# Node update: a wider software pipeline across all five engines, with the stages regrouped

A Trainium2 kernel in raw Bass, reviewed for correctness before it was run.

## The reference

~~~python
import numpy as np
import jax
import jax.numpy as jnp
def _softmax(x, axis=-1):
    return jax.nn.softmax(x, axis=axis)
def _gelu(x):
    return jax.nn.gelu(x, approximate=True)
def _silu(x):
    return jax.nn.silu(x)
def _sigmoid(x):
    return jax.nn.sigmoid(x)
def _layernorm(x, axis=-1, eps=1e-05):
    m = jnp.mean(x, axis=axis, keepdims=True)
    v = jnp.var(x, axis=axis, keepdims=True)
    return (x - m) / jnp.sqrt(v + eps)
def _scatter_add(tgt, idx, src, axis=0):
    return tgt.at[idx].add(src)
def _segment_sum(src, seg, n):
    return jax.ops.segment_sum(src, seg, n)
kernel_name = 'mk_gnn_resnorm_d2_gnn_r8_122367'
def setup_inputs(seed: int=0):
    np.random.seed(seed)
    _w = jnp.asarray
    def _rec_inputs():
        import jax
        import jax.numpy as jnp
        _gk = jax.random.key(seed)
        x = -0.0003713 + 1 * jax.random.normal(jax.random.fold_in(_gk, 1), (12500, 128), jnp.float32)
        _s = jax.random.randint(jax.random.fold_in(_gk, 2), (200000,), 0, 12500, jnp.int32)
        _d = jax.random.randint(jax.random.fold_in(_gk, 3), (200000,), 0, 12500, jnp.int32)
        _loop = jnp.arange(12500, dtype=jnp.int32)
        src = jnp.concatenate([_s, _d, _loop])
        dst = jnp.concatenate([_d, _s, _loop])
        _o = jnp.argsort(dst, stable=True)
        src = src[_o]
        dst = dst[_o]
        edge_attr_32 = jax.random.uniform(jax.random.fold_in(_gk, 11), (412500, 32), jnp.float32, 0.0, 1)
        edge_weight = jax.random.uniform(jax.random.fold_in(_gk, 13), (412500,), jnp.float32, 0.0, 0.999999)
        return (x, src, dst, edge_attr_32, edge_weight)
    x, src, dst, edge_attr_32, edge_weight = _rec_inputs()
    def _L0_gnn_setup():
        import jax, jax.numpy as jnp
        import numpy as np
        LOG2 = float(np.log(2.0))
        def ssp(v):
            return jax.nn.softplus(v) - jnp.asarray(LOG2, v.dtype)
        key = jax.random.key(seed)
        ks = jax.random.split(key, 16)
        N, B, F, R, P = (12500, 128, 64, 32, 200000)
        inp = {'x': jax.random.normal(ks[0], (N, B), jnp.float32), 'f_ij': jax.random.uniform(ks[1], (P, R), jnp.float32), 'rcut_ij': jax.random.uniform(ks[2], (P,), jnp.float32), 'pairlist': jax.random.randint(ks[3], (2, P), 0, N, jnp.int64), 'w_in': jax.random.normal(ks[4], (B, F), jnp.float32) * (1.0 / np.sqrt(B)), 'b_in': jnp.zeros((F,), jnp.float32), 'w_f1': jax.random.normal(ks[5], (R, F), jnp.float32) * (1.0 / np.sqrt(R)), 'b_f1': jnp.zeros((F,), jnp.float32), 'w_f2': jax.random.normal(ks[6], (F, F), jnp.float32) * (1.0 / np.sqrt(F)), 'b_f2': jnp.zeros((F,), jnp.float32), 'w_o1': jax.random.normal(ks[7], (F, B), jnp.float32) * (1.0 / np.sqrt(F)), 'b_o1': jnp.zeros((B,), jnp.float32), 'w_o2': jax.random.normal(ks[8], (B, B), jnp.float32) * (1.0 / np.sqrt(B)), 'b_o2': jnp.zeros((B,), jnp.float32)}
        return inp
    _L0_gnn_all = _L0_gnn_setup()
    _L0_gnn_in = {k: v for k, v in _L0_gnn_all.items() if k in ('w_in', 'b_in', 'w_f1', 'b_f1', 'w_f2', 'b_f2', 'w_o1', 'b_o1', 'w_o2', 'b_o2')}
    del _L0_gnn_all
    def _L1_gnn_setup():
        import jax, jax.numpy as jnp
        import numpy as np
        N_NODES = 12500
        N_EDGES = 400000
        D_IN = 128
        D_OUT = 128
        BN_EPS = 1e-05
        key = jax.random.key(seed)
        k1, k2, k3, k4 = jax.random.split(key, 4)
        x = jax.random.normal(k1, (N_NODES, D_IN), dtype=jnp.float32)
        edge_index = jax.random.randint(k2, (2, N_EDGES), 0, N_NODES, dtype=jnp.int64)
        W = jax.random.normal(k3, (D_IN, D_OUT), dtype=jnp.float32) / np.sqrt(D_IN)
        b = jnp.zeros((D_OUT,), dtype=jnp.float32)
        gamma = jnp.ones((D_OUT,), dtype=jnp.float32)
        beta = jnp.zeros((D_OUT,), dtype=jnp.float32)
        return {'x': x, 'edge_index': edge_index, 'W': W, 'b': b, 'gamma': gamma, 'beta': beta}
    _L1_gnn_all = _L1_gnn_setup()
    _L1_gnn_in = {k: v for k, v in _L1_gnn_all.items() if k in ('W', 'b', 'gamma', 'beta')}
    del _L1_gnn_all
    return {'x': x, 'src': src, 'dst': dst, 'edge_attr_32': edge_attr_32, 'edge_weight': edge_weight, 'L0_gnn_w_in': _L0_gnn_in['w_in'], 'L0_gnn_b_in': _L0_gnn_in['b_in'], 'L0_gnn_w_f1': _L0_gnn_in['w_f1'], 'L0_gnn_b_f1': _L0_gnn_in['b_f1'], 'L0_gnn_w_f2': _L0_gnn_in['w_f2'], 'L0_gnn_b_f2': _L0_gnn_in['b_f2'], 'L0_gnn_w_o1': _L0_gnn_in['w_o1'], 'L0_gnn_b_o1': _L0_gnn_in['b_o1'], 'L0_gnn_w_o2': _L0_gnn_in['w_o2'], 'L0_gnn_b_o2': _L0_gnn_in['b_o2'], 'L1_gnn_W': _L1_gnn_in['W'], 'L1_gnn_b': _L1_gnn_in['b'], 'L1_gnn_gamma': _L1_gnn_in['gamma'], 'L1_gnn_beta': _L1_gnn_in['beta']}
def reference(x, src, dst, edge_attr_32, edge_weight, L0_gnn_w_in, L0_gnn_b_in, L0_gnn_w_f1, L0_gnn_b_f1, L0_gnn_w_f2, L0_gnn_b_f2, L0_gnn_w_o1, L0_gnn_b_o1, L0_gnn_w_o2, L0_gnn_b_o2, L1_gnn_W, L1_gnn_b, L1_gnn_gamma, L1_gnn_beta):
    import jax
    import jax.numpy as jnp
    def _L0_gnn_ref(x, f_ij, rcut_ij, pairlist, w_in, b_in, w_f1, b_f1, w_f2, b_f2, w_o1, b_o1, w_o2, b_o2):
        import jax, jax.numpy as jnp
        import numpy as np
        LOG2 = float(np.log(2.0))
        def ssp(v):
            return jax.nn.softplus(v) - jnp.asarray(LOG2, v.dtype)
        n_atoms = x.shape[0]
        h = x @ w_in + b_in
        Wij = ssp(f_ij @ w_f1 + b_f1) @ w_f2 + b_f2
        Wij = Wij * rcut_ij[:, None]
        idx_i, idx_j = (pairlist[0], pairlist[1])
        x_ij = h[idx_j] * Wij
        agg = jax.ops.segment_sum(x_ij, idx_i, num_segments=n_atoms)
        out = ssp(agg @ w_o1 + b_o1) @ w_o2 + b_o2
        return out
    def _L1_gnn_ref(x, edge_index, W, b, gamma, beta):
        import jax, jax.numpy as jnp
        import numpy as np
        N_NODES = 12500
        N_EDGES = 400000
        D_IN = 128
        D_OUT = 128
        BN_EPS = 1e-05
        N = x.shape[0]
        xw = x @ W
        loop = jnp.arange(N, dtype=edge_index.dtype)
        src = jnp.concatenate([edge_index[0], loop])
        dst = jnp.concatenate([edge_index[1], loop])
        deg = jax.ops.segment_sum(jnp.ones_like(dst, dtype=xw.dtype), dst, num_segments=N)
        dinv = jnp.where(deg > 0, jax.lax.rsqrt(deg), 0.0)
        norm = dinv[src] * dinv[dst]
        msg = xw[src] * norm[:, None]
        out = jax.ops.segment_sum(msg, dst, num_segments=N) + b
        mean = jnp.mean(out, axis=0)
        var = jnp.mean((out - mean) ** 2, axis=0)
        out = (out - mean) * jax.lax.rsqrt(var + BN_EPS) * gamma + beta
        return jax.nn.relu(out)
    edge_index = jnp.stack([src, dst])
    x = _layernorm(x + _L0_gnn_ref(x, edge_attr_32, edge_weight, edge_index, L0_gnn_w_in, L0_gnn_b_in, L0_gnn_w_f1, L0_gnn_b_f1, L0_gnn_w_f2, L0_gnn_b_f2, L0_gnn_w_o1, L0_gnn_b_o1, L0_gnn_w_o2, L0_gnn_b_o2), axis=-1)
    x = _layernorm(x + _L1_gnn_ref(x, edge_index, L1_gnn_W, L1_gnn_b, L1_gnn_gamma, L1_gnn_beta), axis=-1)
    return x
_drawn_inputs = setup_inputs
def setup_inputs(seed=0):
    import zlib
    import numpy as np
    out = dict(_drawn_inputs(seed))
    spreads = {'L0_gnn_b_in': (0.0, 0.1),
     'L0_gnn_b_f1': (0.0, 0.1),
     'L0_gnn_b_f2': (0.0, 0.1),
     'L0_gnn_b_o1': (0.0, 0.1),
     'L0_gnn_b_o2': (0.0, 0.1),
     'L1_gnn_b': (0.0, 0.1),
     'L1_gnn_gamma': (1.0, 0.2),
     'L1_gnn_beta': (0.0, 0.1)}
    factors = {}
    for name, (base, spread) in spreads.items():
        noise = np.random.default_rng([zlib.crc32(name.encode()), seed]).standard_normal(out[name].shape)
        drawn = base * np.exp(spread * noise) if base else spread * noise
        out[name] = jnp.asarray(drawn.astype(out[name].dtype))
    for name, factor in factors.items():
        out[name] = (out[name] * factor).astype(out[name].dtype)
    return out
~~~

## The kernel before

This version passed the check below.

Parts that the change does not touch are left out, as marked.

~~~python
from contextlib import ExitStack
import concourse.bass as bass
from concourse import mybir
F32 = mybir.dt.float32
BF16 = mybir.dt.bfloat16
I32 = mybir.dt.int32
U32 = mybir.dt.uint32
F16 = mybir.dt.float16
ALU = mybir.AluOpType
ACT = mybir.ActivationFunctionType
AX = mybir.AxisListType
P = 128
N, E = 12500, 412500
D, F, R = 128, 64, 32
J = 8
GE = J * P
G = -(-E // GE)
SEEN = G * GE - E
GC = -(-G // P)
GPAD = 416
PAD_NODE = N
TRASH = N + 1
NT = 99 * P
K = 4
NP, NC = 125, 100
B = 4
NB = NC // B
BW = B * NP
LN_EPS = BN_EPS = 1e-5
ZERO_COLS = 1056
ZEROED = 48
BIG = 33082
WORK = 11808
HI = -(-(N + 1) // P)
HALF = HI // 2
CHUNK = 512
TILES = CHUNK // P
SLOTS = 20
GB = 3
CB = GB * GE // CHUNK
NBT = 57
DENSE = NBT * GB
KP = 4
NPG = G - DENSE
FIRST = ((-10, 9), (-6, 7), (0, 7), (2, 8))
SIDE = SLOTS // 2
SHIFT = 512 - HALF
def ready(g, depth):
    return g + 1 + depth
def free(g):
    return g + 1
def over(eng, n, body):
    with eng.Fori(0, n // 2) as i:
        body(2 * i, 0, i)
        body(2 * i + 1, 1, i)
    if n % 2:
        body(n - 1, 0, n // 2)
def pipelined(eng, n, first, step, last):
    first(0, 0, 0)
    with eng.Fori(0, n // 2) as i:
        step(2 * i, 0, i)
        step(2 * i + 1, 1, i)
    last(n - 1, 0, n // 2)
def staged(eng, n, stage):
    def near(g):
        return [(k, k % 2, k // 2) if 0 <= k < n else None for k in (g - 1, g, g + 1)]
    stage(*near(-1))
    stage(*near(0))
    with eng.Fori(0, (n - 3) // 2) as i:
        for g in (1, 2):
            stage(*[(2 * i + k, k % 2, i + k // 2) for k in (g - 1, g, g + 1)])
    for g in (n - 2, n - 1, n):
        stage(*near(g))
INPUTS = {"x": "x", "src": "src", "dst": "dst", "edge_attr": "edge_attr_32", "edge_weight": "edge_weight",
          "w_in": "L0_gnn_w_in", "b_in": "L0_gnn_b_in", "w_f1": "L0_gnn_w_f1", "b_f1": "L0_gnn_b_f1",
          "w_f2": "L0_gnn_w_f2", "b_f2": "L0_gnn_b_f2", "w_o1": "L0_gnn_w_o1", "b_o1": "L0_gnn_b_o1",
          "w_o2": "L0_gnn_w_o2", "b_o2": "L0_gnn_b_o2", "W": "L1_gnn_W", "b": "L1_gnn_b",
          "gamma": "L1_gnn_gamma", "beta": "L1_gnn_beta"}
class Memory:
    def __init__(self, nc, ctx):
        def sb(name, shape, dt=F32):
            return ctx.enter_context(nc.sbuf_tensor(name, shape, dt))
        self.h_tab = nc.dram_tensor("h_tab", [NT, F], F32)
        self.h_parts = nc.dram_tensor("h_parts", [NT, 3 * F], BF16)
        self.y_tab = nc.dram_tensor("y_tab", [NT, D], F32)
        self.y_parts = nc.dram_tensor("y_parts", [NT, 3 * D], BF16)
        self.x1_tab = nc.dram_tensor("x1_tab", [N, D], F32)
        self.agg_tab = [nc.dram_tensor(f"agg_tab{k}", [NT, F], F32) for k in range(K)]
        self.out_tab = [nc.dram_tensor(f"out_tab{k}", [NT, D], F32) for k in range(K)]
        self.src_hl = nc.dram_tensor("src_hl", [GC * P, 2, GE], BF16)
        self.dst_hl = nc.dram_tensor("dst_hl", [GC * P, 2, GE], BF16)
        self.deg_tab = nc.dram_tensor("deg_tab", [2, NT], F32)
        self.dinv_tab = nc.dram_tensor("dinv_tab", [N], F32)
# ... lines 94 to 98 left out
        self.ones = sb("ones", [1, P])
        self.half = sb("half", [P, 1])
        self.base_i = sb("base_i", [1, G + 1], I32)
        self.flag_i = sb("flag_i", [1, 1], I32)
        self.gbb = sb("gbb", [D, 3])
        self.big = sb("big", [P, BIG])
        self.ps = ctx.enter_context(nc.psum_tensor("ps", [P, 8, 512], F32))
# ... lines 106 to 108 left out
        self.work = self.big[:, 16128:16128 + WORK]
        at = 16128 + WORK
        def view(parts, width):
            nonlocal at
# ... lines 113 to 154 left out
        self.agg_added = [ctx.enter_context(nc.semaphore(f"agg_added{k}")) for k in range(K)]
        self.out_added = [ctx.enter_context(nc.semaphore(f"out_added{k}")) for k in range(K)]
def zero_table(eng, table, width, zeros, done):
    flat = table.rearrange("(p r) d -> p (r d)", p=P)
    per = NT * width // P // 3
# ... lines 160 to 167 left out
def setup_stages(nc, m, io):
# ... lines 169 to 203 left out
    with ExitStack() as ctx:
        def sem(name):
            sems.append(nc.alloc_semaphore(name="setup_" + name))
# ... lines 207 to 225 left out
        NW = 13
        hp_rows = m.h_parts[0:N, :].rearrange("(p c) d -> p (c d)", p=NP)
        @block.sync
        def _(sp):
            for name in ("src", "dst"):
                a, t = given[name], ig[name]
                sp.wait_ge(s_pad, 1 if name == "src" else 2)
                full = G // P
                sp.dma_start(t.rearrange("p (c e) -> p c e", c=GC)[:, 0:full, :],
# ... lines 235 to 249 left out
        def _(act):
# ... lines 251 to 262 left out
            act.dma_start(b2_f, io["b_f2"].rearrange("(o d) -> o d", o=1).to_broadcast([3, F])).then_inc(s_b2in, 16)
            act.dma_start(m.bo1_s[:, :], io["b_o1"].rearrange("(p o) -> p o", o=1)).then_inc(s_w, 16)
            act.dma_start(m.bo2_s[:, :], io["b_o2"].rearrange("(o d) -> o d", o=1).to_broadcast([NP, D])).then_inc(s_w, 16)
            for t, v in enumerate((io["b"], io["gamma"], io["beta"])):
# ... lines 267 to 277 left out
            def take_x(q, s):
                nc.scalar.copy(xb[s], m.xs_flat[:, bass.ds(q * (B * D), B * D)]).then_inc(s_xb, 1)
            def stage(before, here, after):
                if here and not (isinstance(here[0], int) and here[0] + 2 >= NB):
                    act.wait_ge(s_xT, ready(here[0], 0))
                    take_x(here[0] + 2, here[1])
                if before:
                    q, s, _ = before
                    act.wait_ge(s_split, 2 * q + 3)
                    nc.scalar.copy(hp[s][:, :, 1, :], h_rest).then_inc(s_mid, 1)
                if after:
                    q, s, _ = after
                    act.wait_ge(s_xT, ready(q, 0))
                    act.wait_ge(s_h, free(q))
                    nc.scalar.copy(xT[s], psT[s]).then_inc(s_xTc, 1)
                if here:
                    q, s, turn = here
                    act.wait_ge(s_h, ready(q, 2))
                    act.wait_ge(s_hst[s], 32 * turn + 32)
                    nc.scalar.copy(hb[s], psH[s]).then_inc(s_hb, 1)
                    nc.scalar.copy(hp[s][:, :, 0, :], psH[s].rearrange("p (t f) -> p t f", t=B)).then_inc(s_hb, 1)
                if before:
                    q, s, turn = before
# ... lines 301 to 350 left out
        def _(pe):
# ... lines 352 to 377 left out
            pe.sem_inc(s_h, 2)
            def turn_x(q, s):
                pe.wait_ge(s_xb, ready(q, 0))
                pe.wait_ge(s_xTc, free(q))
# ... lines 382 to 385 left out
            def products(q, s):
# ... lines 387 to 392 left out
                mm.then_inc(s_h, 1)
            def stage(before, here, after):
                if after:
                    turn_x(*after[:2])
# ... lines 397 to 505 left out
def filter_layer(nc, m, io):
    ps, work = m.ps, m.work
    def slots(at, width, n=2):
        return [work[:, at + width * s:at + width * s + width] for s in range(n)]
    attr = slots(0, J * R)
# ... lines 511 to 537 left out
    NHI = NT // P
# ... lines 539 to 548 left out
    with ExitStack() as ctx:
        def sem(name):
            return ctx.enter_context(nc.semaphore(name))
# ... lines 552 to 570 left out
        def load_edges(sp, g, s, turn, windows, last=False):
            at = E - GE if last else g * GE
            sp.dma_start(attr[s], io["edge_attr"][bass.ds(at, GE), :].rearrange("(p j) r -> p (j r)", p=P)).then_inc(edges_in[s], 16)
            sp.dma_start(srow[s], m.src_hl[bass.ds(g, 1), :, :].rearrange("o t e -> (o t) e")).then_inc(edges_in[s], 16)
            if windows:
                sp.dma_start(drow[s], m.dst_hl[bass.ds(g, 1), :, :].rearrange("o t e -> (o t) e")).then_inc(edges_in[s], 16)
        def load_window(sp, g, s, turn, windows, last=False):
            at = E - GE if last else g * GE
            sp.dma_start(weight[s], io["edge_weight"][bass.ds(at, GE)].rearrange("(p j) -> p j", p=P)).then_inc(window_in[s], 16)
            if windows:
                base = sp.value_load(m.base_i[0:1, bass.ds(g, 1)], min_val=0, max_val=N)
# ... lines 582 to 619 left out
        def pe_hidden(pe, g, s, turn, windows):
            pe.wait_ge(edges_in[s], 16 * (3 if windows else 2) * (turn + 1))
            pe.wait_ge(ln_made, free(g))
            for q in range(2):
                t = pe.transpose(ps_attr[:, P * q:P * q + P], attr[s][:, P * q:P * q + P], m.ident[:, :])
# ... lines 625 to 628 left out
            for q in range(4):
                mm = pe.matmul(ps_hid[:, P * q:P * q + P], m.w1_s[:, q % 2, :], attrT[:, P * (q // 2):P * (q // 2) + P],
                               start=True, stop=True)
            mm.then_inc(hid_made, 1)
        def pe_src(pe, g, s):
            pe.wait_ge(same_done, free(g))
# ... lines 635 to 641 left out
        def pe_filter(pe, g, s):
            pe.wait_ge(hid_done, ready(g, 1))
            pe.wait_ge(weighed_done, free(g))
            pe.matmul(ps_filt, m.ones3[:, :], m.b2_s[:, :], start=True, stop=False, skip_group_check=True)
# ... lines 646 to 649 left out
        def pe_rows(pe, g, s, turn, windows):
            pe.wait_ge(window_in[s], 16 * (2 if windows else 1) * (turn + 1))
            if windows:
                pe.wait_ge(pick_done, 2 * g + 3)
# ... lines 654 to 678 left out
        def tensor_way(pe, windows):
            def stage(before, here, after):
                if after:
                    pe_hidden(pe, *after, windows)
# ... lines 683 to 709 left out
        def act_stage(act, before, here, after):
            if after:
                g = after[0]
                act.wait_ge(attr_turned, ready(g, 0))
                act.wait_ge(hid_made, free(g))
                nc.scalar.copy(attrT, ps_attr).then_inc(attr_copied, 1)
            if before:
                g, s, _ = before
                act.wait_ge(msg_done, ready(g, 1))
                act.wait_ge(sum_made, free(g))
                nc.scalar.copy(parts[s][:, 0:J * F], msg).then_inc(high_done, 1)
            if after:
                g = after[0]
                act.wait_ge(hid_made, ready(g, 1))
                act.wait_ge(hid_done, free(g))
                nc.scalar.activation(log1p, ps_hid, ACT.Abs, bias=m.b1_s[:, 0:1]).then_inc(act_steps, 1)
            if before:
                g, s, _ = before
                act.wait_ge(rest_done, ready(g, 0))
                nc.scalar.copy(parts[s][:, J * F:2 * J * F], msg).then_inc(mid_done, 1)
            if after:
                g = after[0]
                nc.scalar.activation(relu, ps_hid, ACT.Relu, bias=m.b1_s[:, 0:1])
                act.wait_ge(act_steps, 2 * g + 1)
                nc.scalar.activation(log1p, log1p, ACT.Exp, scale=-1.0).then_inc(act_steps, 1)
                act.wait_ge(act_steps, 2 * g + 2)
                nc.scalar.activation(log1p, log1p, ACT.Ln, scale=0.5, bias=m.half[:, 0:1]).then_inc(ln_made, 1)
            if before:
                g, s, _ = before
                act.wait_ge(sum_made, ready(g, 2))
                for k in range(K):
                    act.wait_ge(m.agg_added[k], 32 * g + ZEROED - 32)
                nc.scalar.copy(summed[s], ps_sum).then_inc(sum_copied, 1)
        @block.scalar
        def _(act):
# ... lines 745 to 796 left out
        def dve_hidden(dve, g, s):
            dve.wait_ge(ln_made, ready(g, 1))
            dve.wait_ge(filt_made, free(g))
            nc.vector.tensor_tensor(hid[s], relu, log1p, ALU.add).then_inc(hid_done, 1)
        def dve_message(dve, g, s, turn, windows):
            dve.wait_ge(filt_made, ready(g, 2))
# ... lines 803 to 826 left out
        def vector_way(dve, windows):
            def stage(before, here, after):
                if before:
                    dve_message(dve, *before, windows)
# ... lines 831 to 902 left out
class Norm:
    def __init__(self, m, at, sem):
        def by_row(at, width):
            return m.work[0:NP, at:at + B * width].rearrange("p (t s) -> p t s", t=B)
        self.stats = by_row(at, 6)
# ... lines 908 to 914 left out
def norm_measure(nc, dve, m, norm, q, s):
# ... lines 916 to 927 left out
    nc.vector.tensor_scalar(norm.rstd[s], norm.pair[s][:, :, 1], LN_EPS, None, ALU.add).then_inc(norm.steps, 1)
def norm_root(nc, act, norm, q, s):
    act.wait_ge(norm.steps, 3 * q + 3)
    nc.scalar.activation(norm.rstd[s], norm.rstd[s], ACT.Ln).then_inc(norm.rooted, 1)
    act.wait_ge(norm.rooted, 2 * q + 1)
    nc.scalar.activation(norm.rstd[s], norm.rstd[s], ACT.Exp, scale=-0.5).then_inc(norm.rooted, 1)
def norm_rows(nc, dve, m, norm, q, s, out):
    dve.wait_ge(norm.rooted, 2 * q + 2)
# ... lines 936 to 949 left out
def node_update(nc, m, io):
# ... lines 951 to 958 left out
    xT = work[:, 6144:6144 + BW]
    yb = [work[0:NP, 6656 + 512 * s:7168 + 512 * s] for s in range(2)]
    deg2 = work[0:NP, 7680:7680 + NC]
    half_sum = [work[0:NP, 7952 + 256 * t:8208 + 256 * t] for t in range(2)]
    ps_a, ps_h, ps_o = ps[0:F, 0, 0:BW], ps[:, 1, 0:BW], ps[0:NP, 2, :]
    ps_xT, ps_y, ps_yT = ps[:, 3, 0:BW], ps[0:NP, 4, :], ps[:, 5, 0:BW]
    yp = [work[0:NP, 8500 + 768 * s:9268 + 768 * s].bitcast(BF16).rearrange("p (t n d) -> p t n d", t=B, n=3)
          for s in range(2)]
    y_rest = work[0:NP, 10040:10552]
    rows = m.arena[:, 0:N].rearrange("f (p c) -> f c p", c=NC)
    with ExitStack() as ctx:
        def sem(name):
            return ctx.enter_context(nc.semaphore(name))
        y_high, y_left, y_mid, y_low = sem("y_high"), sem("y_left"), sem("y_mid"), sem("y_low")
        parts_stored = [sem("y_parts_stored0"), sem("y_parts_stored1")]
        x1_stored = [sem("x1_stored0"), sem("x1_stored1")]
        deg_in, dinv_steps, dinv_act, dinv_stored = sem("deg_in"), sem("dinv_steps"), sem("dinv_act"), sem("dinv_stored")
        tabs_in = [sem("tables_in0"), sem("tables_in1")]
        y_stored = [sem("y_stored0"), sem("y_stored1")]
        halves, agg_sum, agg_turned, agg_copied = sem("agg_halves"), sem("agg_summed"), sem("agg_turned"), sem("agg_copied")
        hid_made, act_steps, ln_made, hid_done = sem("hidden_made"), sem("act_order"), sem("hidden_ln"), sem("hidden_done")
        out_made, res_done = sem("out_made"), sem("residual_done")
        x_biased = sem("x_biased")
        norm = Norm(m, 7800, sem)
        x_turned, xT_copied, x_seen = sem("x_turned"), sem("xT_copied"), sem("x_seen")
        y_made, y_scaled, y_turned, yT_copied = sem("y_made"), sem("y_scaled"), sem("y_turned"), sem("yT_copied")
        block = ctx.enter_context(nc.Block())
        @block.sync
        def _(sp):
            sp.dma_start(m.dinv[:, :], m.deg_tab[0, 0:N].rearrange("(p c) -> p c", p=NP)).then_inc(deg_in, 16)
            sp.dma_start(deg2, m.deg_tab[1, 0:N].rearrange("(p c) -> p c", p=NP)).then_inc(deg_in, 16)
            def load(q, s):
                for k in range(K):
                    sp.dma_start(tabs[s][:, k, :],
                                 m.agg_tab[k][0:N, :].rearrange("(p c) d -> p (c d)", p=NP)[:, bass.ds(q * (B * F), B * F)]
                                 ).then_inc(tabs_in[s], 16)
            def store(q, s):
                sp.wait_ge(norm.normed, ready(q, 2))
                sp.dma_start(m.x1_tab.rearrange("(p c) d -> p (c d)", p=NP)[:, bass.ds(q * (B * D), B * D)],
                             xn[s]).then_inc(x1_stored[s], 16)
                sp.wait_ge(y_scaled, ready(q, 1))
                sp.dma_start(m.y_tab[0:N, :].rearrange("(p c) d -> p (c d)", p=NP)[:, bass.ds(q * (B * D), B * D)],
                             yb[s]).then_inc(y_stored[s], 16)
                sp.wait_ge(y_low, ready(q, 1))
                sp.dma_start(m.y_parts[0:N, :].rearrange("(p c) d -> p (c d)", p=NP)[:, bass.ds(q * (B * 3 * D), B * 3 * D)],
                             yp[s].rearrange("p t n d -> p (t n d)")).then_inc(parts_stored[s], 16)
            load(0, 0)
            load(1, 1)
            sp.wait_ge(dinv_steps, 2)
            sp.dma_start(m.dinv_tab.rearrange("(p c) -> p c", p=NP), m.dinv[:, :]).then_inc(dinv_stored, 16)
            def stage(before, here, after):
                if here and not (isinstance(here[0], int) and here[0] + 2 >= NB):
                    g, s, _ = here
                    sp.wait_ge(agg_sum, ready(g, 2))
                    load(g + 2, s)
                if before:
                    store(*before[:2])
            staged(sp, NB, stage)
            sp.wait_ge(y_stored[0], 16 * (NB // 2 + 2))
            sp.wait_ge(y_stored[1], 16 * (NB // 2 + 1))
            sp.wait_ge(parts_stored[0], 16 * (NB // 2 + 2))
            sp.wait_ge(parts_stored[1], 16 * (NB // 2 + 1))
            sp.wait_ge(x1_stored[0], 16 * (NB // 2 + 2))
            sp.wait_ge(x1_stored[1], 16 * (NB // 2 + 1))
            sp.wait_ge(dinv_stored, 16)
        @block.gpsimd
        def _(pool):
            pool.sem_inc(agg_sum, 2)
            pool.sem_inc(y_low, 1)
            def sum_tables(g, s, turn):
                pool.wait_ge(tabs_in[s], 16 * K * (turn + 1))
                pool.sem_inc(x_seen, 1)
                pool.wait_ge(agg_sum, ready(g, 1))
                pool.sem_inc(x_seen, 1)
                for t in range(2):
                    add = nc.gpsimd.tensor_tensor(half_sum[t], tabs[s][:, 2 * t, :], tabs[s][:, 2 * t + 1, :], ALU.add)
                add.then_inc(halves, 1)
                pool.wait_ge(agg_turned, free(g))
                pool.sem_inc(x_seen, 1)
                pool.wait_ge(halves, ready(g, 0))
                pool.sem_inc(x_seen, 1)
                nc.gpsimd.tensor_tensor(agg[s], half_sum[0], half_sum[1], ALU.add).then_inc(agg_sum, 1)
                rows_here = m.xs[:, bass.ds(g * B, B), :]
                nc.gpsimd.tensor_tensor(rows_here, rows_here, m.bo2_s[:, :].unsqueeze(1).to_broadcast([NP, B, D]),
                                        ALU.add).then_inc(x_biased, 1)
            def split_y(g, s):
                y4 = yb[s].rearrange("p (t d) -> p t d", t=B)
                left = y_rest.rearrange("p (t d) -> p t d", t=B)
                pool.wait_ge(y_high, ready(g, 0))
                pool.sem_inc(x_seen, 1)
                pool.wait_ge(y_low, free(g))
                pool.sem_inc(x_seen, 1)
                nc.gpsimd.tensor_tensor(left, y4, yp[s][:, :, 0, :], ALU.subtract).then_inc(y_left, 1)
                pool.wait_ge(y_mid, ready(g, 0))
                pool.sem_inc(x_seen, 1)
                nc.gpsimd.tensor_tensor(yp[s][:, :, 2, :], left, yp[s][:, :, 1, :], ALU.subtract).then_inc(y_low, 1)
            def stage(before, here, after):
                if after:
                    sum_tables(*after)
                if before:
                    split_y(*before[:2])
            staged(pool, NB, stage)
        @block.tensor
        def _(pe):
            pe.sem_inc(agg_turned, 2)
            pe.sem_inc(out_made, 2)
            pe.sem_inc(x_turned, 2)
            pe.sem_inc(y_turned, 2)
            def output(g, s):
                pe.wait_ge(hid_done, ready(g, 1))
                pe.wait_ge(res_done, free(g))
                for t in range(B):
                    mm = pe.matmul(ps_o[:, D * t:D * t + D], hid[s][:, NP * t:NP * t + NP], m.wo2_s[:, :],
                                   start=True, stop=True)
                mm.then_inc(out_made, 1)
            def turn_x(g, s):
                pe.wait_ge(norm.normed, ready(g, 2))
                pe.wait_ge(xT_copied, free(g))
                for t in range(B):
                    tr = pe.transpose(ps_xT[:, NP * t:NP * t + NP], xn[s][:, D * t:D * t + D],
                                      m.ident[0:NP, 0:NP])
                tr.then_inc(x_turned, 1)
            def turn_agg(g, s):
                pe.wait_ge(agg_sum, ready(g, 2))
                pe.wait_ge(agg_copied, free(g))
                for t in range(B):
                    tr = pe.matmul(ps_a[:, NP * t:NP * t + NP], agg[s][:, F * t:F * t + F], m.ident[0:NP, 0:NP],
                                   start=True, stop=True)
                tr.then_inc(agg_turned, 1)
            def times_w(g):
                pe.wait_ge(xT_copied, ready(g, 1))
                pe.wait_ge(y_scaled, free(g))
                for t in range(B):
                    mm = pe.matmul(ps_y[:, D * t:D * t + D], xT[:, NP * t:NP * t + NP], m.W_s[:, :],
                                   start=True, stop=True)
                mm.then_inc(y_made, 1)
            def hidden(g):
                pe.wait_ge(agg_copied, ready(g, 1))
                pe.wait_ge(ln_made, free(g))
                pe.matmul(ps_h, m.wo1_s[:, :], aggT, start=True, stop=True).then_inc(hid_made, 1)
            def turn_y(g, s):
                pe.wait_ge(y_scaled, ready(g, 1))
                pe.wait_ge(yT_copied, free(g))
                for t in range(B):
                    tr = pe.transpose(ps_yT[:, NP * t:NP * t + NP], yb[s][:, D * t:D * t + D], m.ident[0:NP, 0:NP])
                tr.then_inc(y_turned, 1)
            def stage(before, here, after):
                if after:
                    turn_agg(*after[:2])
                if here:
                    output(*here[:2])
                if before:
                    turn_x(*before[:2])
                if after:
                    hidden(after[0])
                if before:
                    times_w(before[0])
                    turn_y(*before[:2])
            staged(pe, NB, stage)
        @block.scalar
        def _(act):
            act.wait_ge(dinv_steps, 1)
            nc.scalar.activation(m.dinv[:, :], m.dinv[:, :], ACT.Sqrt).then_inc(dinv_act, 1)
            act.preload_act_table_set("natural_log_exp_and_others")
            act.sem_inc(agg_copied, 1)
            act.sem_inc(ln_made, 1)
            act.sem_inc(xT_copied, 1)
            act.sem_inc(y_scaled, 1)
            act.sem_inc(y_stored[0], 16)
            act.sem_inc(y_stored[1], 16)
            act.sem_inc(parts_stored[0], 16)
            act.sem_inc(parts_stored[1], 16)
            act.wait_ge(dinv_steps, 2)
            def stage(before, here, after):
                if after:
                    g = after[0]
                    act.wait_ge(agg_turned, ready(g, 2))
                    if not isinstance(g, int) or g:
                        act.wait_ge(hid_made, g)
                    nc.scalar.copy(aggT, ps_a).then_inc(agg_copied, 1)
                if before:
                    g = before[0]
                    act.wait_ge(x_turned, ready(g, 2))
                    if not isinstance(g, int) or g:
                        act.wait_ge(y_made, g)
                    nc.scalar.copy(xT, ps_xT).then_inc(xT_copied, 1)
                if after:
                    g = after[0]
                    act.wait_ge(hid_made, ready(g, 0))
                    act.wait_ge(hid_done, free(g))
                    nc.scalar.activation(log1p, ps_h, ACT.Abs, bias=m.bo1_s[:, 0:1]).then_inc(act_steps, 1)
                    nc.scalar.activation(relu, ps_h, ACT.Relu, bias=m.bo1_s[:, 0:1])
                if before:
                    g, s, turn = before
                    act.wait_ge(y_made, ready(g, 0))
                    act.wait_ge(y_stored[s], 16 * turn + 16)
                    act.wait_ge(y_turned, free(g))
                    for t in range(B):
                        last = nc.scalar.activation(yb[s][:, D * t:D * t + D], ps_y[:, D * t:D * t + D], ACT.Copy,
                                                    scale=m.dinv[:, bass.ds(g * B + t, 1)])
                    last.then_inc(y_scaled, 1)
                    act.wait_ge(y_scaled, ready(g, 1))
                    act.wait_ge(parts_stored[s], 16 * turn + 16)
                    nc.scalar.copy(yp[s][:, :, 0, :], yb[s].rearrange("p (t d) -> p t d", t=B)).then_inc(y_high, 1)
                if after:
                    g = after[0]
                    act.wait_ge(act_steps, 2 * g + 1)
                    nc.scalar.activation(log1p, log1p, ACT.Exp, scale=-1.0).then_inc(act_steps, 1)
                    act.wait_ge(act_steps, 2 * g + 2)
                    nc.scalar.activation(log1p, log1p, ACT.Ln, scale=0.5, bias=m.half[:, 0:1]).then_inc(ln_made, 1)
                if here:
                    norm_root(nc, act, norm, *here[:2])
                if before:
                    g, s, _ = before
                    act.wait_ge(y_left, ready(g, 0))
                    nc.scalar.copy(yp[s][:, :, 1, :], y_rest.rearrange("p (t d) -> p t d", t=B)).then_inc(y_mid, 1)
            staged(act, NB, stage)
        @block.vector
        def _(dve):
            dve.sem_inc(x1_stored[0], 16)
            dve.sem_inc(x1_stored[1], 16)
            dve.sem_inc(norm.normed, 2)
            dve.sem_inc(hid_done, 1)
            dve.sem_inc(res_done, 1)
            dve.sem_inc(yT_copied, 1)
            dve.wait_ge(deg_in, 32)
            nc.vector.scalar_tensor_tensor(m.dinv[:, :], m.dinv[:, :], 1.0, deg2, ALU.add, ALU.add).then_inc(dinv_steps, 1)
            nc.vector.memset(m.arena[:, N:NT], 0.0)
            dve.wait_ge(dinv_act, 1)
            nc.vector.reciprocal(m.dinv[:, :], m.dinv[:, :]).then_inc(dinv_steps, 1)
            def stage(before, here, after):
                if here:
                    g, s, _ = here
                    dve.wait_ge(x_biased, ready(g, 0))
                    dve.sem_inc(norm.waited, 1)
                    dve.wait_ge(out_made, ready(g, 2))
                    rows_here = m.xs_flat[:, bass.ds(g * (B * D), B * D)]
                    nc.vector.tensor_tensor(rows_here, rows_here, ps_o, ALU.add).then_inc(res_done, 1)
                    dve.wait_ge(res_done, ready(g, 1))
                    norm_measure(nc, dve, m, norm, g, s)
                if after:
                    g, s, _ = after
                    dve.wait_ge(ln_made, ready(g, 1))
                    dve.wait_ge(out_made, free(g))
                    nc.vector.tensor_tensor(hid[s], relu, log1p, ALU.add).then_inc(hid_done, 1)
                if here:
                    g, s, turn = here
                    dve.wait_ge(x1_stored[s], 16 * turn + 16)
                    dve.sem_inc(norm.waited, 1)
                    dve.wait_ge(x_turned, free(g))
                    dve.sem_inc(norm.waited, 1)
                    norm_rows(nc, dve, m, norm, g, s, xn[s])
                if before:
                    g = before[0]
                    dve.wait_ge(y_turned, ready(g, 2))
                    nc.vector.tensor_copy(rows[:, bass.ds(g * B, B), :],
                                          ps_yT.rearrange("f (t p) -> f t p", t=B)).then_inc(yT_copied, 1)
            staged(dve, NB, stage)
def graph_layer(nc, m, io):
    ps, work = m.ps, m.work
    def slots(at, width):
        return [work[:, at + width * s:at + width * s + width] for s in range(2)]
    grow = slots(0, J * D)
    gidx = [v.bitcast(U32) for v in slots(4096, J)]
    drow = [v[0:2, :].bitcast(BF16) for v in slots(4160, GE // 2)]
    same = slots(2048, J * P)
    summed = slots(5200, J * D)
    sidx = [v.bitcast(U32) for v in slots(7250, J)]
    earlier = slots(7270, J)
    first = work[:, 7290:7290 + J]
    dstT = work[:, 7300:7300 + J]
    tabs = work[0:NP, 7400:7400 + K * B * D]
    total = work[0:NP, 9448:9448 + B * D]
    ps_cnt = [ps[:, 2 * s:2 * s + 2, :] for s in range(2)]
    ps_rows = ps[:, 4, 0:3 * D]
    ps_win = [ps[:, 5 + s, 0:P] for s in range(2)]
# ... lines 1235 to 1240 left out
    with ExitStack() as ctx:
        def sem(name):
            return ctx.enter_context(nc.semaphore(name))
# ... lines 1244 to 1262 left out
        def hot_lo(i, t):
            return m.one_lo[:, P * (TILES * i + t):P * (TILES * i + t) + P]
        def batches(eng, unit, done):
            for h in range(2):
                unit(0, h, True, False)
# ... lines 1268 to 1365 left out
        def dense_copies(act):
            act.sem_inc(cnt_copied, 2)
            def copy(k, u, h, i):
                act.wait_ge(cnt_made, ready(k, 2))
                act.wait_ge(applied, free(u))
# ... lines 1371 to 1377 left out
            def rows(b):
                act.wait_ge(applied, 2 * b + 4)
                act.wait_ge(comb_made, free(b))
                nc.scalar.copy(m.rows, ps_rows).then_inc(rows_out, 1)
            act.wait_ge(cols_put, 8)
            for i in range(CB):
# ... lines 1384 to 1594 left out
        def _(sp):
            flag = sp.value_load(m.flag_i[0:1, 0:1], min_val=0, max_val=1)
            with sp.If(flag == 0):
                def load(g, s, turn):
                    sp.wait_ge(same_done, g)
                    sp.dma_start(drow[s], m.dst_hl[bass.ds(g, 1), :, :].rearrange("o t e -> (o t) e")).then_inc(loaded[s], 16)
# ... lines 1601 to 1618 left out
        def _(act):
            flag = act.value_load(m.flag_i[0:1, 0:1], min_val=0, max_val=1)
            with act.If(flag == 0):
                act.sem_inc(sum_copied, 1)
                for k in range(K):
                    act.wait_ge(m.out_added[k], ZEROED)
                def copy(g, s, turn):
                    act.wait_ge(sum_made, ready(g, 2))
                    for k in range(K):
                        act.wait_ge(m.out_added[k], 32 * g + ZEROED - 32)
                    nc.scalar.copy(summed[s], ps_sum).then_inc(sum_copied, 1)
                over(act, G, copy)
            with act.Else():
# ... lines 1632 to 1675 left out
def norm_and_store(nc, m, io):
# ... lines 1677 to 1687 left out
    with ExitStack() as ctx:
        def sem(name):
            return ctx.enter_context(nc.semaphore(name))
# ... lines 1691 to 1700 left out
        def _(sp):
            def load(q, s, turn):
                sp.wait_ge(spread, free(q))
                sp.dma_start(drow[s], m.dinv_tab[bass.ds(q * BW, BW)].rearrange("(o n) -> o n", o=1)).then_inc(row_in[s], 16)
            over(sp, NB, load)
            flat = io["out"].rearrange("(p c) d -> p (c d)", p=NP)
            def store(q, s, turn):
                sp.wait_ge(norm.normed, ready(q, 2))
                sp.dma_start(flat[:, bass.ds(q * (B * D), B * D)], xn[s]).then_inc(stored[s], 16)
# ... lines 1710 to 1729 left out
        def _(act):
# ... lines 1731 to 1737 left out
            act.preload_act_table_set("natural_log_exp_and_others")
            def stage(before, here, after):
                if after:
                    q, s, _ = after
                    act.wait_ge(turned_back, free(q))
                    nc.scalar.activation(turned[s].rearrange("f (t p) -> f t p", t=B), rows[:, bass.ds(q * B, B), :],
                                         ACT.Relu, bias=shift, scale=scale).then_inc(relu_done, 1)
                if before:
                    q, s, turn = before
# ... lines 1747 to 1752 left out
        def _(dve):
# ... lines 1754 to 1771 left out
            dve.wait_ge(bn_ready, 1)
            nc.vector.tensor_tensor(scale, std, m.gbb[:, 1:2], ALU.mult).then_inc(bn_ready, 1)
            dve.wait_ge(bn_agg, 4)
            dve.wait_ge(bn_ready, 2)
            nc.vector.tensor_tensor(mean_scale, mean_b, scale, ALU.mult).then_inc(bn_ready, 1)
            dve.wait_ge(bn_ready, 3)
            nc.vector.tensor_tensor(shift, m.gbb[:, 2:3], mean_scale, ALU.subtract).then_inc(bn_ready, 1)
# ... lines 1779 to 1783 left out
            def residual(q, s, turn):
# ... lines 1785 to 1788 left out
                norm_measure(nc, dve, m, norm, q, s)
            def stage(before, here, after):
                if before:
                    norm_shift(nc, dve, norm, *before[:2])
# ... lines 1793 to 1803 left out
def kernel(**inputs):
# ... lines 1805 to 1809 left out
    for name, given in INPUTS.items():
        a = np.ascontiguousarray(inputs[given])
        arrays[f"in_{name}"] = a
        io[name] = nc.dram_tensor(f"in_{name}", a.shape, mybir.dt.from_np(a.dtype), kind="ExternalInput").ap()
    io["out"] = nc.dram_tensor("out", (N, D), F32, kind="ExternalOutput").ap()
# ... lines 1815 to 1818 left out
~~~

## The change

The node update between the two graph layers walks 25 row batches. It used a three-position schedule in which each engine handled the batch before, here and after. The new helper `staged_wide` exposes six positions, from two batches back to three ahead, so the table loads can run further ahead. The turning of y, its bf16 splitting and the store of its parts move one trip later, where their inputs should already be finished. The arithmetic, buffers and semaphore meanings are meant to stay as they were; only the order of work inside each engine changes.

~~~diff
--- before.py
+++ after.py
@@ -70,8 +70,18 @@
         for g in (1, 2):
             stage(*[(2 * i + k, k % 2, i + k // 2) for k in (g - 1, g, g + 1)])
     for g in (n - 2, n - 1, n):
         stage(*near(g))
+def staged_wide(eng, n, stage):
+    def near(k):
+        return {d: (k + d, (k + d) % 2, (k + d) // 2) if 0 <= k + d < n else None for d in range(-2, 4)}
+    for k in range(-3, 4):
+        stage(near(k))
+    with eng.Fori(0, (n - 7) // 2) as i:
+        for c in (4, 5):
+            stage({d: (2 * i + c + d, (c + d) % 2, i + (c + d) // 2) for d in range(-2, 4)})
+    for k in range(n - 3, n + 2):
+        stage(near(k))
 INPUTS = {"x": "x", "src": "src", "dst": "dst", "edge_attr": "edge_attr_32", "edge_weight": "edge_weight",
           "w_in": "L0_gnn_w_in", "b_in": "L0_gnn_b_in", "w_f1": "L0_gnn_w_f1", "b_f1": "L0_gnn_b_f1",
           "w_f2": "L0_gnn_w_f2", "b_f2": "L0_gnn_b_f2", "w_o1": "L0_gnn_w_o1", "b_o1": "L0_gnn_b_o1",
           "w_o2": "L0_gnn_w_o2", "b_o2": "L0_gnn_b_o2", "W": "L1_gnn_W", "b": "L1_gnn_b",
@@ -991,30 +1001,35 @@
                 for k in range(K):
                     sp.dma_start(tabs[s][:, k, :],
                                  m.agg_tab[k][0:N, :].rearrange("(p c) d -> p (c d)", p=NP)[:, bass.ds(q * (B * F), B * F)]
                                  ).then_inc(tabs_in[s], 16)
-            def store(q, s):
+            def store_x(q, s):
                 sp.wait_ge(norm.normed, ready(q, 2))
                 sp.dma_start(m.x1_tab.rearrange("(p c) d -> p (c d)", p=NP)[:, bass.ds(q * (B * D), B * D)],
                              xn[s]).then_inc(x1_stored[s], 16)
+            def store_y(q, s):
                 sp.wait_ge(y_scaled, ready(q, 1))
                 sp.dma_start(m.y_tab[0:N, :].rearrange("(p c) d -> p (c d)", p=NP)[:, bass.ds(q * (B * D), B * D)],
                              yb[s]).then_inc(y_stored[s], 16)
+            def store_parts(q, s):
                 sp.wait_ge(y_low, ready(q, 1))
                 sp.dma_start(m.y_parts[0:N, :].rearrange("(p c) d -> p (c d)", p=NP)[:, bass.ds(q * (B * 3 * D), B * 3 * D)],
                              yp[s].rearrange("p t n d -> p (t n d)")).then_inc(parts_stored[s], 16)
             load(0, 0)
             load(1, 1)
             sp.wait_ge(dinv_steps, 2)
             sp.dma_start(m.dinv_tab.rearrange("(p c) -> p c", p=NP), m.dinv[:, :]).then_inc(dinv_stored, 16)
-            def stage(before, here, after):
-                if here and not (isinstance(here[0], int) and here[0] + 2 >= NB):
-                    g, s, _ = here
-                    sp.wait_ge(agg_sum, ready(g, 2))
-                    load(g + 2, s)
-                if before:
-                    store(*before[:2])
-            staged(sp, NB, stage)
+            def stage(at):
+                if at[3] and not (isinstance(at[3][0], int) and at[3][0] < 2):
+                    g, s, _ = at[3]
+                    sp.wait_ge(agg_sum, ready(g, 0))
+                    load(g, s)
+                if at[-2]:
+                    store_parts(*at[-2][:2])
+                if at[-1]:
+                    store_y(*at[-1][:2])
+                    store_x(*at[-1][:2])
+            staged_wide(sp, NB, stage)
             sp.wait_ge(y_stored[0], 16 * (NB // 2 + 2))
             sp.wait_ge(y_stored[1], 16 * (NB // 2 + 1))
             sp.wait_ge(parts_stored[0], 16 * (NB // 2 + 2))
             sp.wait_ge(parts_stored[1], 16 * (NB // 2 + 1))
@@ -1051,14 +1066,14 @@
                 nc.gpsimd.tensor_tensor(left, y4, yp[s][:, :, 0, :], ALU.subtract).then_inc(y_left, 1)
                 pool.wait_ge(y_mid, ready(g, 0))
                 pool.sem_inc(x_seen, 1)
                 nc.gpsimd.tensor_tensor(yp[s][:, :, 2, :], left, yp[s][:, :, 1, :], ALU.subtract).then_inc(y_low, 1)
-            def stage(before, here, after):
-                if after:
-                    sum_tables(*after)
-                if before:
-                    split_y(*before[:2])
-            staged(pool, NB, stage)
+            def stage(at):
+                if at[1]:
+                    sum_tables(*at[1])
+                if at[-2]:
+                    split_y(*at[-2][:2])
+            staged_wide(pool, NB, stage)
         @block.tensor
         def _(pe):
             pe.sem_inc(agg_turned, 2)
             pe.sem_inc(out_made, 2)
@@ -1101,21 +1116,22 @@
                 pe.wait_ge(yT_copied, free(g))
                 for t in range(B):
                     tr = pe.transpose(ps_yT[:, NP * t:NP * t + NP], yb[s][:, D * t:D * t + D], m.ident[0:NP, 0:NP])
                 tr.then_inc(y_turned, 1)
-            def stage(before, here, after):
-                if after:
-                    turn_agg(*after[:2])
-                if here:
-                    output(*here[:2])
-                if before:
-                    turn_x(*before[:2])
-                if after:
-                    hidden(after[0])
-                if before:
-                    times_w(before[0])
-                    turn_y(*before[:2])
-            staged(pe, NB, stage)
+            def stage(at):
+                if at[1]:
+                    turn_agg(*at[1][:2])
+                if at[-2]:
+                    turn_y(*at[-2][:2])
+                if at[-1]:
+                    turn_x(*at[-1][:2])
+                if at[0]:
+                    output(*at[0][:2])
+                if at[1]:
+                    hidden(at[1][0])
+                if at[-1]:
+                    times_w(at[-1][0])
+            staged_wide(pe, NB, stage)
         @block.scalar
         def _(act):
             act.wait_ge(dinv_steps, 1)
             nc.scalar.activation(m.dinv[:, :], m.dinv[:, :], ACT.Sqrt).then_inc(dinv_act, 1)
@@ -1128,52 +1144,61 @@
             act.sem_inc(y_stored[1], 16)
             act.sem_inc(parts_stored[0], 16)
             act.sem_inc(parts_stored[1], 16)
             act.wait_ge(dinv_steps, 2)
-            def stage(before, here, after):
-                if after:
-                    g = after[0]
-                    act.wait_ge(agg_turned, ready(g, 2))
-                    if not isinstance(g, int) or g:
-                        act.wait_ge(hid_made, g)
-                    nc.scalar.copy(aggT, ps_a).then_inc(agg_copied, 1)
-                if before:
-                    g = before[0]
-                    act.wait_ge(x_turned, ready(g, 2))
-                    if not isinstance(g, int) or g:
-                        act.wait_ge(y_made, g)
-                    nc.scalar.copy(xT, ps_xT).then_inc(xT_copied, 1)
-                if after:
-                    g = after[0]
-                    act.wait_ge(hid_made, ready(g, 0))
-                    act.wait_ge(hid_done, free(g))
-                    nc.scalar.activation(log1p, ps_h, ACT.Abs, bias=m.bo1_s[:, 0:1]).then_inc(act_steps, 1)
-                    nc.scalar.activation(relu, ps_h, ACT.Relu, bias=m.bo1_s[:, 0:1])
-                if before:
-                    g, s, turn = before
-                    act.wait_ge(y_made, ready(g, 0))
-                    act.wait_ge(y_stored[s], 16 * turn + 16)
-                    act.wait_ge(y_turned, free(g))
-                    for t in range(B):
-                        last = nc.scalar.activation(yb[s][:, D * t:D * t + D], ps_y[:, D * t:D * t + D], ACT.Copy,
-                                                    scale=m.dinv[:, bass.ds(g * B + t, 1)])
-                    last.then_inc(y_scaled, 1)
-                    act.wait_ge(y_scaled, ready(g, 1))
-                    act.wait_ge(parts_stored[s], 16 * turn + 16)
-                    nc.scalar.copy(yp[s][:, :, 0, :], yb[s].rearrange("p (t d) -> p t d", t=B)).then_inc(y_high, 1)
-                if after:
-                    g = after[0]
-                    act.wait_ge(act_steps, 2 * g + 1)
-                    nc.scalar.activation(log1p, log1p, ACT.Exp, scale=-1.0).then_inc(act_steps, 1)
-                    act.wait_ge(act_steps, 2 * g + 2)
-                    nc.scalar.activation(log1p, log1p, ACT.Ln, scale=0.5, bias=m.half[:, 0:1]).then_inc(ln_made, 1)
-                if here:
-                    norm_root(nc, act, norm, *here[:2])
-                if before:
-                    g, s, _ = before
-                    act.wait_ge(y_left, ready(g, 0))
-                    nc.scalar.copy(yp[s][:, :, 1, :], y_rest.rearrange("p (t d) -> p t d", t=B)).then_inc(y_mid, 1)
-            staged(act, NB, stage)
+            def copy_agg(g):
+                act.wait_ge(agg_turned, ready(g, 2))
+                if not isinstance(g, int) or g:
+                    act.wait_ge(hid_made, g)
+                nc.scalar.copy(aggT, ps_a).then_inc(agg_copied, 1)
+            def copy_x(g):
+                act.wait_ge(x_turned, ready(g, 2))
+                if not isinstance(g, int) or g:
+                    act.wait_ge(y_made, g)
+                nc.scalar.copy(xT, ps_xT).then_inc(xT_copied, 1)
+            def abs_relu(g):
+                act.wait_ge(hid_made, ready(g, 0))
+                act.wait_ge(hid_done, free(g))
+                nc.scalar.activation(log1p, ps_h, ACT.Abs, bias=m.bo1_s[:, 0:1]).then_inc(act_steps, 1)
+                nc.scalar.activation(relu, ps_h, ACT.Relu, bias=m.bo1_s[:, 0:1])
+            def exp_ln(g):
+                act.wait_ge(act_steps, 2 * g + 1)
+                nc.scalar.activation(log1p, log1p, ACT.Exp, scale=-1.0).then_inc(act_steps, 1)
+                act.wait_ge(act_steps, 2 * g + 2)
+                nc.scalar.activation(log1p, log1p, ACT.Ln, scale=0.5, bias=m.half[:, 0:1]).then_inc(ln_made, 1)
+            def scale_y(g, s, turn):
+                act.wait_ge(y_made, ready(g, 0))
+                act.wait_ge(y_stored[s], 16 * turn + 16)
+                act.wait_ge(y_turned, free(g))
+                for t in range(B):
+                    last = nc.scalar.activation(yb[s][:, D * t:D * t + D], ps_y[:, D * t:D * t + D], ACT.Copy,
+                                                scale=m.dinv[:, bass.ds(g * B + t, 1)])
+                last.then_inc(y_scaled, 1)
+            def high_part(g, s, turn):
+                act.wait_ge(y_scaled, ready(g, 1))
+                act.wait_ge(parts_stored[s], 16 * turn + 16)
+                nc.scalar.copy(yp[s][:, :, 0, :], yb[s].rearrange("p (t d) -> p t d", t=B)).then_inc(y_high, 1)
+            def mid_part(g, s):
+                act.wait_ge(y_left, ready(g, 0))
+                nc.scalar.copy(yp[s][:, :, 1, :], y_rest.rearrange("p (t d) -> p t d", t=B)).then_inc(y_mid, 1)
+            def stage(at):
+                if at[1]:
+                    copy_agg(at[1][0])
+                if at[-2]:
+                    mid_part(*at[-2][:2])
+                if at[-1]:
+                    copy_x(at[-1][0])
+                if at[1]:
+                    abs_relu(at[1][0])
+                if at[0]:
+                    norm_root(nc, act, norm, *at[0][:2])
+                if at[-1]:
+                    scale_y(*at[-1])
+                if at[1]:
+                    exp_ln(at[1][0])
+                if at[-1]:
+                    high_part(*at[-1])
+            staged_wide(act, NB, stage)
         @block.vector
         def _(dve):
             dve.sem_inc(x1_stored[0], 16)
             dve.sem_inc(x1_stored[1], 16)
@@ -1185,36 +1210,34 @@
             nc.vector.scalar_tensor_tensor(m.dinv[:, :], m.dinv[:, :], 1.0, deg2, ALU.add, ALU.add).then_inc(dinv_steps, 1)
             nc.vector.memset(m.arena[:, N:NT], 0.0)
             dve.wait_ge(dinv_act, 1)
             nc.vector.reciprocal(m.dinv[:, :], m.dinv[:, :]).then_inc(dinv_steps, 1)
-            def stage(before, here, after):
-                if here:
-                    g, s, _ = here
+            def stage(at):
+                if at[0]:
+                    g, s, turn = at[0]
                     dve.wait_ge(x_biased, ready(g, 0))
                     dve.sem_inc(norm.waited, 1)
                     dve.wait_ge(out_made, ready(g, 2))
                     rows_here = m.xs_flat[:, bass.ds(g * (B * D), B * D)]
                     nc.vector.tensor_tensor(rows_here, rows_here, ps_o, ALU.add).then_inc(res_done, 1)
                     dve.wait_ge(res_done, ready(g, 1))
                     norm_measure(nc, dve, m, norm, g, s)
-                if after:
-                    g, s, _ = after
-                    dve.wait_ge(ln_made, ready(g, 1))
-                    dve.wait_ge(out_made, free(g))
-                    nc.vector.tensor_tensor(hid[s], relu, log1p, ALU.add).then_inc(hid_done, 1)
-                if here:
-                    g, s, turn = here
                     dve.wait_ge(x1_stored[s], 16 * turn + 16)
                     dve.sem_inc(norm.waited, 1)
                     dve.wait_ge(x_turned, free(g))
                     dve.sem_inc(norm.waited, 1)
                     norm_rows(nc, dve, m, norm, g, s, xn[s])
-                if before:
-                    g = before[0]
+                if at[1]:
+                    g, s, _ = at[1]
+                    dve.wait_ge(ln_made, ready(g, 1))
+                    dve.wait_ge(out_made, free(g))
+                    nc.vector.tensor_tensor(hid[s], relu, log1p, ALU.add).then_inc(hid_done, 1)
+                if at[-1]:
+                    g = at[-1][0]
                     dve.wait_ge(y_turned, ready(g, 2))
                     nc.vector.tensor_copy(rows[:, bass.ds(g * B, B), :],
                                           ps_yT.rearrange("f (t p) -> f t p", t=B)).then_inc(yT_copied, 1)
-            staged(dve, NB, stage)
+            staged_wide(dve, NB, stage)
 def graph_layer(nc, m, io):
     ps, work = m.ps, m.work
     def slots(at, width):
         return [work[:, at + width * s:at + width * s + width] for s in range(2)]
~~~

## The check

The check is the build for the chip, then a run in the instruction-level simulator with its race detector on. The run must end, and the outputs must be finite and agree with the reference within bounds. The ways it can end:

A. it passes
B. a data race: two accesses to the same memory (SBUF, PSUM or DRAM) that nothing orders, a PSUM bank conflict among them
C. a semaphore race: a wait that different increments can meet, or an increment or clear that is not ordered with a wait and can change what the wait sees
D. deadlock or hang: instructions wait on each other for ever, whether the build finds the cycle, the simulator stops, or the run times out
E. NaN or inf turns up in an output or on the way
F. wrong values: finite, but they differ from the reference by more than the check allows
G. a read of memory that was never written or still holds another tile's data, or an access out of bounds
H. the build refuses the kernel: no space, an operand or instruction that the hardware rules do not allow, or a check of the builder such as low-precision accumulation
I. the chip stops the program with an error

## The review, before the run

**Trip coverage.** NB is 25. The prologue runs k = -3..3. The loop runs (25-7)//2 = 9 times with c = 4, 5, so k = 4..21. The epilogue runs `range(n - 3, n + 2)`, so k = 22..26. In the loop k+d spans 2..24, so no bound is crossed, and slot `(c + d) % 2` and turn `i + (c + d) // 2` match g%2 and g//2. Every offset therefore sees batches 0..24 exactly once. Loads 0 and 1 are skipped by `at[3][0] < 2`, having been issued earlier.

**Deadlock (the doubtful place).** DVE at trip k waits for `y_turned, ready(g, 2)` with g = k-1. PE issues `turn_y(k-1)` only at trip k+1, behind `turn_agg(k+2)`, so DVE waits on a later PE trip.
- `turn_agg(k+2)` needs sum k+2 from Pool trip k+1, and `copy_agg(k+1)` from ACT trip k.
- That sum needs load k+2 (SP trip k-1) and the end of Pool trip k, whose split k-2 needs `mid_part(k-2)` in ACT trip k.
- `turn_y(k-1)` needs `scale_y(k-1)` in ACT trip k, behind `norm_root(k)`. DVE's measurement for that root comes earlier in the same DVE trip.
- It also needs `yT_copied` through k-2, from DVE trip k-1.

Nothing here needs DVE beyond the blocked copy, so there is no cycle. The tail closes too: DVE at k=25 waits for the turn PE makes at k=26.

SP now stores y before x. `norm_rows(k)` needs `store_x(k-2)`, from SP trip k-1, after `scale_y(k-2)` in ACT trip k-1 and split k-3 in Pool trip k-1. None of these needs DVE trip k.

**Loads.** The wait becomes `agg_sum, ready(g, 0)` = g+1. With the initial 2, that means sums 0..g-2 are done: the same guard on `tabs[s]` as before.

**yb, two slots.** The next writer, `scale_y(g+2)`, waits for `y_stored[s]` and for `y_turned` >= g+3, which covers turns through g. Pool's read has no direct guard there. However, `mid_part(g+1)` comes earlier in that ACT trip and waits for `y_left` >= g+2, covering both that read and the older `high_part`.

**yp and y_rest.**
- `high_part(g)` waits for `parts_stored[s]`, so store g-2 has finished. The mid and low writes follow it through `y_high`, `y_left` and `y_mid`.
- `y_rest` is single; Pool waits for `y_low, free(g)`, which follows the previous `y_mid`.

**Other single buffers.**
- `xT` is guarded by `y_made`, and `aggT` by `hid_made`.
- `relu` and `log1p` are guarded by `hid_done`; exp and ln keep their `act_steps` waits although `norm_root` and `scale_y` stand between.
- `xn` keeps `x1_stored` and `x_turned`, and `hid` keeps `out_made`.
- `rstd[s]` is rewritten two batches later, after DVE has waited for that root.

**PSUM.** Each product keeps its own bank, 0 to 5. Every refill waits for the evacuation semaphore, including `yT_copied` for bank 5. The Trainium skill's page "PSUM — Partial Sum Buffer" calls for guarding by bank, and these waits do. Each matmul is a complete start/stop group, so accumulation does not change.

**Semaphores.** No two stores on one slot's semaphore are in flight together, because the next store descends from the wait on the previous one. That matters because, as the Trainium skill's "DMA: Bandwidth & Descriptors" says, partial completions of two transfers can mix. The final y counts are 16*14 and 16*13: one seed plus 13 and 12 stores. The parts and x1 counts match. `x_seen` and `norm.waited` only count up in the code shown.

**Build, shapes, numerics.** Tuple arities match every call. Int-only tests still see ints in the prologue and expressions in the loop. Shapes, dtypes and operations are unchanged. SP holds a few more distinct loop expressions, a small register risk.

Least trusted: DVE's copy at `at[-1]` against PE's turn at `at[-2]`, which traces clean above. The bodies of `norm_measure` and `norm_rows` are not fully shown, but their order among themselves is kept.

A 90%, B 3%, C 1%, D 3%, E 0.5%, F 1%, G 0.5%, H 1%, I 0%.

Forecast: A.

## The result

The version passed the check. It also gave the right result on a Trainium2 chip.

## Which parts matter

Each of these was run through the same check:

- the change without its part at lines 1105 to 1175 (from `def stage(before, here, after):`) of the kernel before: passed the check

## Why

The version passed, and the chip run also gave the right result. The run without the part at lines 1105 to 1175 decides one point. There PE and ACT keep the old order under `staged`, while SP, Pool and DVE use `staged_wide`, and that mixture passed too. In that mixture the engines do not count trips alike, and the semaphores still order the batches. Each place below is traced in the code; no slip named here was run.

**Trip coverage.** With n = 25, the prologue runs k = -3..3, nine loop trips run k = 4..21, and the epilogue runs k = 22..26. Each offset from -2 to 3 sees batches 0..24 once. An epilogue of `range(n - 3, n + 1)` would drop k = 26, and with it `split_y(24)`, `store_parts(24)` and `turn_y(24)`; DVE would then wait for a turn that never comes. The helper also needs an odd n: for n = 26, nine trips end at 21 and the epilogue starts at 23.

**Table loads.** `sp.wait_ge(agg_sum, ready(g, 0))` asks for g+1. Pool's `pool.sem_inc(agg_sum, 2)` supplies two, so sums 0..g-2 are done when `load(g, s)` refills the slot that sum g-2 read. The old code asked for `ready(g, 2)`, but its g was two batches lower, so the guard is unchanged. Had the 2 stayed, the wait would cover sum g. In code order, SP's wait stands before `load(g, s)`. Pool's `tabs_in[s]` wait stands before sum g. SP would wait for Pool's sum and Pool for SP's load, for ever.

**DVE's copy against PE's turn.** At DVE trip k the last work waits for `turn_y(k-1)`, which PE issues at trip k+1 through `at[-2]`. That turn needs `scale_y(k-1)`, which ACT runs at trip k after `norm_root(k)`. The root needs `norm_measure(k)`, which DVE has already issued earlier in trip k. Had the copy been put ahead of the `at[0]` block, DVE's wait would stand before `norm_measure(k)`, ACT's wait in `norm_root(k)` before `scale_y(k-1)`, and PE's wait on `y_scaled` before the turn. That is a closed cycle.

**The y buffers.** `scale_y(g+2)` reuses the `yb` slot of batch g. `y_stored[s]` covers the store, and `act.wait_ge(y_turned, free(g))` covers PE's read: for g+2 it asks for g+3, less the seed of 2, so turns 0..g are done. Pool's read is covered by ACT's own order, because `mid_part(g+1)` comes earlier and waits for `y_left` of g+2. In the mixed run `mid_part(g+1)` also precedes `scale_y(g+2)`, one ACT trip earlier. The single `y_rest` is guarded by `pool.wait_ge(y_low, free(g))`: with a seed of 1 it holds until `split_y(g-1)` has finished.

**PSUM.** Each product keeps its own bank and its refill wait. In bank 5, `pe.wait_ge(yT_copied, free(g))` with a seed of 1 means copies 0..g-1 are done before turn g.

**Stores.** The final waits of 16*14 and 16*13 match one seed plus 13 even and 12 odd batches. SP now stores y before x; `norm_rows(k)` needs the x store of k-2, whose y store needs only earlier DVE trips.

**Not settled.** Nothing shows whether the new schedule is faster, or which of the regrouped parts matter for speed. SP, Pool and DVE were not run on their own in the old order. Most of `norm_measure` and `norm_rows` is left out above, so their inner waits are inferred from the pass.

## On a chip

A simulator pass leaves open the real spacing of DMA completions and of accesses to one PSUM bank; the Trainium skill's page "PSUM — Partial Sum Buffer" says colliding engines raise an error and may return wrong data. Here the chip run was right, which settles it for that run, and the semaphore guards traced above do not depend on timing.

## The review in hindsight

The forecast of A was right. The deciding step was the chain from "DVE waits on a later PE trip" back to `scale_y(k-1)`, `norm_root(k)` and a measurement that DVE has already issued in the same trip. It was done trip by trip, and the `agg_sum` count, with the seed included, shows the load guard unchanged.

One real gap: that chain lists what `turn_agg(k+2)` and `turn_y(k-1)` need but skips the rest of PE trip k, which must finish first. `output(k)` there waits for `hid_done` of batch k, from DVE trip k-1, and `times_w(k-1)` waits for ACT's `copy_x(k-1)` and for `y_scaled` through k-2. Both close, so the conclusion stands.

The place named as least trusted was the right one to trace. The run with PE and ACT left in the old order passed as well, so correctness does not rest on that offset. The review also did not state that `staged_wide` needs an odd n, though repeating its count for n = 26 would have shown it.

## What to carry to other kernels

When a software pipeline is widened or its stages regrouped, list prologue, loop and epilogue trips with the real batch count, and check that every offset sees every batch once. When an index in a wait changes meaning, recount its threshold with the seed included. For each wait that now points at a later trip of another engine, follow the chain back until it reaches work the waiter has already issued. Find what orders each reuse of a buffer in semaphores, or in a wait that stands earlier in one engine's own order: the mixed-schedule run passed, so that mixture did not rely on PE and ACT sharing trip numbers with the other three engines.
